# A change to a kernel

A Trainium2 kernel in raw Bass. Each change is traced through the code before it is run; then its result is given, and at the end why.

## The inputs

From the reference program:

~~~python
kernel_name = 'mk_prb_d1_jaxref_r4_4ffff2'
~~~

The reference program's inputs, by name, type and shape:

~~~text
L0_attn_x: float32 [16, 512, 256]
L0_attn_log_lambda: float32 [64]
L0_attn_B_w: float32 [64, 256]
L0_attn_C_w: float32 [256, 64]
L0_attn_D_skip: float32 [256]
L0_attn_ssm_norm_w: float32 [256]
L0_attn_ffn_norm_w: float32 [256]
L0_attn_w1: float32 [688, 256]
L0_attn_w2: float32 [256, 688]
L0_attn_w3: float32 [688, 256]
L0_ffn_gate_w: float32 [32, 256]
L0_ffn_gate_bias: float32 [32]
L0_ffn_w_gate: float32 [32, 128, 256]
L0_ffn_w_up: float32 [32, 128, 256]
L0_ffn_w_down: float32 [32, 256, 128]
L0_ffn_sh_gate: float32 [256, 256]
L0_ffn_sh_up: float32 [256, 256]
L0_ffn_sh_down: float32 [256, 256]
~~~

## The kernel

This version passes the check below. Parts that the changes do not touch are left out, as marked.

~~~python
from contextlib import ExitStack
import concourse.bass as bass
from concourse import mybir
P = 128
F32 = mybir.dt.float32
BF16 = mybir.dt.bfloat16
U32 = mybir.dt.uint32
ALU = mybir.AluOpType
ACT = mybir.ActivationFunctionType
AX_X = mybir.AxisListType.X
ds = bass.ds
D = 256
DC = D // P
N_STATE = 64
D_FF = 688
FT = -(-D_FF // P)
E = 32
NG = 8
EG = E // NG
TOP_GROUPS = 4
K = 8
INNER = 128
SHARED = 256
ROUTE_SCALE = 2.5
LN_EPS = 1e-5
RMS_EPS = 1e-6
ACCS = 4
ROW = D + 2
WEXP = 3 * D
GT = 4
G = GT * P
def is_(i, n):
    return isinstance(i, int) and i == n
class Steps:
    def __init__(self, eng, sem):
        self.eng, self.sem, self.base, self.n = eng, sem, 0, 0
    def done(self, ins):
        ins.then_inc(self.sem, 1)
        self.n += 1
    def wait(self):
        self.eng.wait_ge(self.sem, self.base + self.n)
    def enter(self, i, per):
        self.start = (self.base, self.n, per)
        self.base, self.n = self.base + self.n + i * per, 0
    def leave(self, count):
        base, n, per = self.start
        assert self.n == per, (self.n, per)
        self.base, self.n = base + n + count * per, 0
def build(nc, x, log_lambda, BT, CT, D_skip, ssm_w, ssm_w_col, ffn_w_col, w13T, w2T, gateT, gate_bias, wexp,
          shguT, shdT, out):
    T = x.shape[0]
    NT = T // P
    GROUPS = T // G
    NTILE = T * K // P + E
    NSLOT = NTILE * P
    PAIRS = NTILE // 2
    RING = 8
    CH = FT + SHARED // P
    TE_C = -(-NTILE // P)
    W = NT * E
    MAIN = GROUPS - 3
    FIRST = 1
    EARLY = 8
    BATCH = 11
    LAST = FIRST + -(-(2 * NT - EARLY) // BATCH)
    STAGED = 58
    CHUNK = 5
    FW = 2 * D
    UT = P * FW // D
    UNITS = MAIN * G // UT
    LOOP = 4
    assert LAST == MAIN - 1 == 3 + 2 * LOOP + 1 and GROUPS == 16 and PAIRS % RING == 0 and RING == CH
    assert STAGED % 2 == 0 and 2 * STAGED <= EARLY + (LAST - 1 - FIRST) * BATCH and BATCH * LOOP % 4 == 0
    assert all(CHUNK * (g - 1) <= min((EARLY + BATCH * (g - 1)) // 2, GT * (g + 2)) for g in range(FIRST + 1, LAST))
    sorted_rows = nc.dram_tensor("sorted_rows", [NSLOT + P, ROW], F32).ap()
    accs = [nc.dram_tensor(f"acc{a}", [T + P, D], F32).ap() for a in range(ACCS)]
    tile_expert_dram = nc.dram_tensor("tile_expert_dram", [P * TE_C], U32).ap()
    with ExitStack() as ctx:
        def sb(name, shape, dt=F32):
            return ctx.enter_context(nc.sbuf_tensor(name, shape, dt))
        def sem(name):
            return ctx.enter_context(nc.semaphore(name))
        big = sb("big", [P, E * WEXP])
        xs = big[:, 0:NT * D].rearrange("p (t d) -> p t d", d=D)
        tables = big[:, NT * D:NT * D + 3 * W].rearrange("p (k n) -> p k n", k=3)
        order_te = tables[:, 0, :].rearrange("p (t e) -> p t e", e=E)
        weight_te = tables[:, 1, :].rearrange("p (t e) -> p t e", e=E)
        slot_te = tables[:, 2, :].rearrange("p (t e) -> p t e", e=E)
        w13 = sb("w13", [P, 2, DC, D_FF])
        w2 = sb("w2", [P, FT, D])
        shgu = sb("shgu", [P, 2, DC, SHARED])
        shd = sb("shd", [P, SHARED // P, D])
        bT = sb("bT", [P, DC, N_STATE])
        cT = sb("cT", [N_STATE, D])
        gT = sb("gT", [P, DC, E])
        skip_w = sb("skip_w", [P, D])
        ssmw_row = sb("ssmw_row", [P, D])
        ssmw_col = sb("ssmw_col", [P, DC])
        ffnw_col = sb("ffnw_col", [P, DC])
        bias_row = sb("bias_row", [P, E])
        loglam = sb("loglam", [N_STATE, 1])
        lam = sb("lam", [N_STATE, 1])
        ident = sb("ident", [P, P])
        before = sb("before", [P, P], BF16)
        ones_bf = sb("ones_bf", [P, P], BF16)
# ... lines 106 to 114 left out
        pad_row = sb("pad_row", [P, ROW])
        pad_starts = sb("pad_starts", [P, E], U32)
        bn6 = sb("bn6", [P, 2, GT, 6])
        mv4 = sb("mv4", [P, 2, GT, 2])
        mv = sb("mv", [P, NT, 2])
        rstd = sb("rstd", [P, NT])
        nmr = sb("nmr", [P, NT])
        rinv = sb("rinv", [P, NT])
        ssz = sb("ssz", [P, GT])
        rz = sb("rz", [P, GT])
        te_u = sb("te_u", [P, TE_C], U32)
        te_row = sb("te_row", [1, P * TE_C], U32)
        ARENA = 13568
        arena = sb("arena", [P, ARENA])
        at = [0]
        def take(n):
            at[0] += n
            assert at[0] <= ARENA
            return arena[:, at[0] - n:at[0]]
        xn = take(GT * D).rearrange("p (t d) -> p t d", d=D)
        xT = take(DC * G).rearrange("p (c n) -> p c n", c=DC)
        bu = take(GT * N_STATE).rearrange("p (t n) -> p t n", n=N_STATE)
        hs = take(G)[0:N_STATE, :]
        lam_b = take(G)[0:N_STATE, :]
        x1 = take(GT * D).rearrange("p (t d) -> p t d", d=D)
        at_z = at[0]
        z = take(GT * D).rearrange("p (t d) -> p t d", d=D)
        at_zT = at[0]
        zT = take(DC * G).rearrange("p (c n) -> p c n", c=DC)
        at_h = at[0]
        h = take(CH * G).rearrange("p (f n) -> p f n", n=G)
        gate = [take(G) for _ in range(2)]
        at_part = at[0]
        part = [take(GT * D).rearrange("p (t d) -> p t d", d=D) for _ in range(2)]
        at[0] = at_h
        a0_xn = [take(GT * D).rearrange("p (t d) -> p t d", d=D) for _ in range(2)]
        a0_xT = [take(DC * G).rearrange("p (c n) -> p c n", c=DC) for _ in range(2)]
        a0_lT = [take(G)[0:E, :] for _ in range(2)]
        assert at[0] <= at_part
        spare = big[:, NT * D + 3 * W:]
        sel_et = spare[:, 0:W // 2].bitcast(BF16)
        restart_te = spare[:, W // 2:W].bitcast(BF16)
        restart_et = sb("restart_et", [P, 512], BF16)
        flat_stages = [st[:, :, :].rearrange("p k w -> p (k w)") for st in stages]
        work, sel = (st[:, 0:W] for st in flat_stages)
        logits, masked = tables[:, 0, :], tables[:, 0, :]
        scores = tables[:, 1, :]
        sc = tables[:, 2, :]
        repl = work
# ... lines 164 to 166 left out
        hi01, lo01, hi23, lo23 = (work[:, k * NT * NG:(k + 1) * NT * NG] for k in range(4))
        gs, rank, beats = (sel[:, k * NT * NG:(k + 1) * NT * NG] for k in range(3))
        gs_tg, rank_tg, beats_tg = (a.rearrange("p (t g) -> p t g", g=NG) for a in (gs, rank, beats))
        flat_meta = meta[:, :, :, :].rearrange("p a k e -> p (a k e)")
        ne, ntf, endt, base, nt_f, ones_e, full_f = (flat_meta[:, j * E:(j + 1) * E] for j in range(7))
        nt_u, full_u = nt_f.bitcast(U32), full_f.bitcast(U32)
        full = flat_meta[:, 7 * E:8 * E]
        den = flat_meta[:, 8 * E:8 * E + NT]
        te_cmp = sel[:, 0:TE_C * E].rearrange("p (c e) -> p c e", e=E)
        te_f = sel[:, TE_C * E:TE_C * E + TE_C]
        tile_i = sb("tile_i", [P, TE_C], U32)
        tile_f = sb("tile_f", [P, TE_C])
        max8 = sb("max8", [P, 2, GT * 2, K])
        rows = [st[:, 2 * ROW * j:2 * ROW * (j + 1)].rearrange("p (s w) -> p s w", w=ROW)
                for st in flat_stages for j in range(RING // 2)]
        at[0] = 0
        eg = [take(2 * INNER).rearrange("p (s i) -> p s i", i=INNER) for _ in range(2)]
        eh = [take(2 * INNER).rearrange("p (s i) -> p s i", i=INNER) for _ in range(2)]
        assert at[0] <= GT * D
        at[0] = at_z
        rT = [take(2 * D) for _ in range(2)]
        assert at[0] <= at_zT
        at[0] = at_h
        ey = [take(2 * D).rearrange("p (s d) -> p s d", d=D) for _ in range(RING)]
        ehT = [take(2 * P) for _ in range(2)]
        assert at[0] <= at_part
        at_big = [0]
        def take_big(n):
            at_big[0] += n
            return big[:, at_big[0] - n:at_big[0]]
        f_in = [[take_big(FW) for _ in range(ACCS)] for _ in range(4)]
        f_out = [take_big(FW) for _ in range(4)]
        f_tail = [[take_big(GT * D).rearrange("p (t d) -> p t d", d=D) for _ in range(ACCS)]
                  for _ in range(MAIN, GROUPS)]
        x_last = take_big(GT * D).rearrange("p (t d) -> p t d", d=D)
        assert at_big[0] <= E * WEXP
        ps = ctx.enter_context(nc.psum_tensor("ps", [P, 8, 512], F32))
        x_loaded = [sem(f"x_loaded{j}") for j in range(4)]
        router_loaded = sem("router_loaded")
        consts_loaded = sem("consts_loaded")
        consts_made = sem("consts_made")
        pool_step = sem("pool_step")
        dve_step = sem("dve_step")
        act_step = sem("act_step")
        var_ready = sem("var_ready")
        std_ready = sem("std_ready")
        nmr_ready = sem("nmr_ready")
        a0_xn_dve = sem("a0_xn_dve")
        a0_xn_act = sem("a0_xn_act")
        a0_xposed = sem("a0_xposed")
        a0_xT_ready = sem("a0_xT_ready")
# ... lines 218 to 236 left out
        te_stored = sem("te_stored")
        te_loaded = sem("te_loaded")
        lam_ready = sem("lam_ready")
        xn_ready = sem("xn_ready")
# ... lines 241 to 243 left out
        bu_scaled = sem("bu_scaled")
        buT_ready = sem("buT_ready")
        hs_ready = sem("hs_ready")
        y_ready = sem("y_ready")
        x1_ready = sem("x1_ready")
        rms_z_ready = sem("rms_z_ready")
        z_ready = sem("z_ready")
        zposed = sem("zposed")
        zT_ready = sem("zT_ready")
        gu_ready = sem("gu_ready")
        gate_ready = sem("gate_ready")
        h_made = sem("h_made")
        down_ready = sem("down_ready")
        part_ready = sem("part_ready")
        part_stored = [sem(f"part_stored{j}") for j in range(2)]
        stage_x = [sem(f"stage_x{j}") for j in range(4)]
        stage_meta = [sem(f"stage_meta{j}") for j in range(4)]
        scattered = [sem(f"scattered{j}") for j in range(4)]
        x_tail_loaded = sem("x_tail_loaded")
        x_last_loaded = sem("x_last_loaded")
        wexp_loaded = sem("wexp_loaded")
        rows_loaded = [sem(f"rows_loaded{j}") for j in range(RING)]
        rposed = sem("rposed")
        rT_ready = sem("rT_ready")
        egu_ready = sem("egu_ready")
        eg_ready = sem("eg_ready")
        eh_ready = sem("eh_ready")
        ehposed = sem("ehposed")
        ehT_ready = sem("ehT_ready")
        ey_ready = sem("ey_ready")
        ey_act = sem("ey_act")
        ey_dve = sem("ey_dve")
        ey_stored = [sem(f"ey_stored{j}") for j in range(RING)]
        f_loaded = [sem(f"f_loaded{j}") for j in range(4)]
        f_summed = [sem(f"f_summed{j}") for j in range(4)]
        f_tail_loaded = [sem(f"f_tail_loaded{g}") for g in range(MAIN, GROUPS)]
        f_stored = [sem(f"f_stored{j}") for j in range(4)]
        block = ctx.enter_context(nc.Block())
        CONSTS = 13
        WEXP_LOADS = (LAST - 2) + 1 + 8
        def f_rows(s):
            return P if s < CH - 1 else D_FF - (FT - 1) * P
        def scattered_half(g, s, at):
            if is_(g, FIRST):
                which = {s: [s - CH // 2] for s in range(CH // 2, CH)} | {CH: range(CH // 2, EARLY)}
            elif isinstance(g, int) and not FIRST < g <= LAST:
                which = {}
            elif is_(g, LAST):
                which = {0: [0], 1: [1], 2: [2, 3], 3: [4], 4: [5], 5: [6, 7], 6: [8], 7: [9, 10]}
            else:
                which = {s: [s] for s in range(CH)} | {CH: range(CH, BATCH)}
            tile, half = at
            return [(tile + (half + i) // 2, (half + i) // 2 % 2, (half + i) % 2) for i in which.get(s, [])
                    if not is_(g, LAST) or half + i < 2 * NT]
        F_STEPS = {MAIN: [2, 3, 5, 6, 7, CH, CH, CH], MAIN + 1: [*range(CH), CH], MAIN + 2: [*range(CH), CH]}
        assert sum(map(len, F_STEPS.values())) == UNITS
        def f_steps(g, s):
            if not isinstance(g, int) or g < MAIN:
                return []
            first = sum(len(F_STEPS[k]) for k in range(MAIN, g))
            return [first + i for i, at_s in enumerate(F_STEPS[g]) if at_s == s]
        def apart(eng, *waits):
            values = [v if isinstance(v, int) else eng.to_reg(v) for _, v in waits]
            eng.wait_ge(consts_made, 1)
            for (s, _), v in zip(waits, values):
                eng.wait_ge(s, v)
        def groups(eng, body, step=None, per=0):
            def at(g):
                return (0, EARLY + (g - FIRST - 1) * BATCH if g > FIRST else 0)
            for g in range(3):
                body(g, g % 2, at(g))
            with eng.Fori(0, 2) as it:
                if step:
                    step.enter(it, per)
                for j in range(LOOP):
                    body(LOOP * it + 3 + j, (3 + j) % 2, (it * (LOOP * BATCH // 2), at(3 + j)[1]))
                if step:
                    step.leave(2)
            for g in range(MAIN - 2, MAIN):
                body(g, g % 2, at(g))
        LEAD = 3
        def exists(g):
            return not isinstance(g, int) or 0 <= g < GROUPS
        def a0_groups(eng, body, step=None, per=0):
            for g in range(-LEAD, 4):
# ... lines 329 to 338 left out
        def x_of(g):
            if is_(g, GROUPS - 2):
                return x_tail[:, :, :]
            return x_last if is_(g, GROUPS - 1) else xs[:, ds(g * GT, GT), :]
        def first_apart(eng, count, body):
            body(0)
            with eng.Fori(1, count) as i:
                body(i)
        def pairs(eng, body):
            for n in range(1, RING):
                body(n, n)
            with eng.Fori(0, PAIRS // RING - 2) as it:
                for q in range(RING):
                    body(RING * it + RING + q, q)
            for q in range(RING):
                body(PAIRS - RING + q, q)
        def rank_bank(b):
            return [6, 2, 4, 6][b]
        def store_padding(eng, half, done):
            eng.wait_ge(starts_ready, 1)
            eng.wait_ge(padded, 16)
            with eng.Fori(0, E // 2) as e:
                start = eng.value_load(pad_starts[0:1, ds(e + half * (E // 2), 1)], min_val=0, max_val=NSLOT)
                eng.dma_start(sorted_rows[ds(start, P), :], pad_row[:, :]).then_inc(done, 16)
        @block.sync
        def _(sp):
            def load_x(it):
                for j in range(4):
                    if not is_(it, 0):
                        sp.wait_ge(x_loaded[j], 16 * it)
                    sp.dma_start(xs[:, ds((4 * it + j) * GT, GT), :],
                                 x[ds((4 * it + j) * G, G), :].rearrange("(t p) d -> p t d", p=P)
                                 ).then_inc(x_loaded[j], 16)
            load_x(0)
# ... lines 373 to 390 left out
            def zero_acc(a, g):
                sp.dma_start(accs[a][ds(g * G, G), :].rearrange("(t p) d -> p t d", p=P),
                             pad_row[:, 0:D].unsqueeze(1).to_broadcast([P, GT, D])).then_inc(accs_zeroed, 16)
            def zero_accs(g):
                for a in range(1, ACCS):
                    sp.wait_ge(h_made, CH * g + 2 * a)
                    zero_acc(a, g)
                if isinstance(g, int) and g < GROUPS - MAIN:
                    for a in range(ACCS):
                        zero_acc(a, MAIN + g)
            def turn_tile_experts():
                sp.wait_ge(te_ready, 1)
                sp.dma_start(tile_expert_dram.rearrange("(p c) -> p c", c=TE_C), te_u[:, :]).then_inc(te_stored, 16)
                sp.wait_ge(te_stored, 16)
                sp.dma_start(te_row[:, :], tile_expert_dram.rearrange("(a n) -> a n", a=1)).then_inc(te_loaded, 16)
            def load_wexp(lo, hi):
                sp.dma_start(big[:, lo:hi], wexp[:, lo:hi]).then_inc(wexp_loaded, 16)
            def store_part(g, par, _):
                if is_(g, 1):
                    store_padding(sp, 0, padded)
                zero_accs(g)
                if is_(g, LAST):
                    for first, n in ((0, STAGED), (STAGED, NT - STAGED)):
                        sp.wait_ge(stage_x[3], (first + n) // 2)
                        sp.wait_ge(stage_meta[3], (first + n) // 2)
                        load_wexp(max(first, (LAST - 2) * CHUNK) * D, (first + n) * D)
                        for k in range(3):
                            load_wexp(NT * D + k * W + first * E, NT * D + k * W + (first + n) * E)
                sp.wait_ge(part_ready, g + 1)
                sp.dma_start(accs[0][ds(g * G, G), :].rearrange("(t p) d -> p t d", p=P), part[par]
                             ).then_inc(part_stored[par], 16)
                if is_(g, 1):
                    turn_tile_experts()
                if is_(g, 2):
                    load_wexp(NT * D + 3 * W, E * WEXP)
                if not isinstance(g, int) or FIRST < g < LAST:
                    sp.wait_ge(stage_x[3], (CHUNK + 1) // 2 * (g - 1))
                    at = (g - 2) * CHUNK * D
                    sp.dma_start(big[:, ds(at, CHUNK * D)], wexp[:, ds(at, CHUNK * D)]).then_inc(wexp_loaded, 16)
            groups(sp, store_part)
            sp.dma_start(x_tail[:, :, :], x[(GROUPS - 2) * G:(GROUPS - 1) * G, :].rearrange("(t p) d -> p t d", p=P)
                         ).then_inc(x_tail_loaded, 16)
            for j in range(4):
                sp.wait_ge(scattered[j], 16 * (K // 2) * (NT // 2))
            def load_rows(it):
                for q in range(RING):
                    if not is_(it, 0):
                        sp.wait_ge(ey_stored[q], 32 * it)
                    sp.dma_start(rows[q], sorted_rows[ds((RING * it + q) * 2 * P, 2 * P), :]
                                 .rearrange("(s p) w -> p s w", p=P)).then_inc(rows_loaded[q], 16)
            first_apart(sp, PAIRS // RING, load_rows)
            for q in range(RING):
                sp.wait_ge(ey_stored[q], 32 * (PAIRS // RING))
            def load_sums(u):
                for a in range(ACCS):
                    sp.dma_start(f_in[u % 4][a], accs[a][u * UT:(u + 1) * UT, :].rearrange("(p k) d -> p (k d)", p=P)
                                 ).then_inc(f_loaded[u % 4], 16)
            def load_tail_sums(g):
                for a in range(ACCS):
                    sp.dma_start(f_tail[g - MAIN][a], accs[a][g * G:(g + 1) * G, :]
                                 .rearrange("(t p) d -> p t d", p=P)).then_inc(f_tail_loaded[g - MAIN], 16)
            def store_sums(u):
                sp.wait_ge(f_summed[u % 4], u // 4 + 1)
                sp.dma_start(out[u * UT:(u + 1) * UT, :].rearrange("(p k) d -> p (k d)", p=P), f_out[u % 4]
                             ).then_inc(f_stored[u % 4], 16)
                if u + 4 < UNITS:
                    load_sums(u + 4)
            for u in range(4):
                load_sums(u)
            sp.dma_start(x_last, x[(GROUPS - 1) * G:, :].rearrange("(t p) d -> p t d", p=P)
                         ).then_inc(x_last_loaded, 16)
            for g in range(MAIN, GROUPS):
                for s in range(CH + 1):
                    if s == 4:
                        load_tail_sums(g)
# ... lines 466 to 475 left out
        def _(pool):
            step = Steps(pool, pool_step)
            step.done(nc.gpsimd.memset(ident[:, :], 0.0))
            step.done(nc.gpsimd.memset(before[:, :], 1.0))
            nc.gpsimd.memset(ones_bf[:, :], 1.0)
# ... lines 481 to 489 left out
            step.wait()
            nc.gpsimd.affine_select(out=ident[:, :], in_=ident[:, :], compare_op=ALU.not_equal, fill=1.0, base=0,
                                    pattern=[[-1, P]], channel_multiplier=1)
            nc.gpsimd.affine_select(out=before[:, :], in_=before[:, :], compare_op=ALU.is_gt, fill=0.0, base=0,
# ... lines 494 to 501 left out
            def scatter_tiles(it):
                for j in range(4):
                    par, half = divmod(j, 2)
                    apart(pool, (stage_x[j], it + 1), (stage_meta[j], it + 1))
                    for k in range(K // 2 * half, K // 2 * (half + 1)):
                        pool.indirect_dma_start(
                            out=sorted_rows,
                            out_offset=bass.IndirectOffsetOnAxis(ap=stage_idx[par][:, k:k + 1], axis=0),
                            in_=stages[par][:, k, :], in_offset=None).then_inc(scattered[j], 16)
            first_apart(pool, NT // 2, scatter_tiles)
            pool.wait_ge(accs_zeroed, 16 * (ACCS + (ACCS - 1) * MAIN + ACCS * (GROUPS - MAIN)))
            for par in range(2):
                pool.wait_ge(part_stored[par], 16 * len(range(par, MAIN, 2)))
            def add_results(it):
                for q in range(RING):
                    waits = [(ey_act, RING * it + (q + 1)), (ey_dve, RING * it + (q + 1))]
                    if q >= 2:
                        waits.append((ey_stored[q - 2], 32 * it + 32))
                    elif not is_(it, 0):
                        waits.append((ey_stored[q + RING - 2], 32 * it))
                    apart(pool, *waits)
                    for s in range(2):
# ... lines 524 to 529 left out
        def _(act):
# ... lines 531 to 533 left out
            def a0_std(g):
                act.wait_ge(var_ready, g + 1)
                nc.scalar.activation(rstd[:, ds(g * GT, GT)], mv[:, ds(g * GT, GT), 1], ACT.Sqrt, bias=ln_eps[:, :]
                                     ).then_inc(std_ready, 1)
            def a0_normalise(g, par):
                apart(act, (nmr_ready, g + 1))
                for t in range(GT // 2, GT):
                    i = g * GT + t
                    last = nc.scalar.activation(a0_xn[par][:, t, :], xs[:, ds(i, 1), :].rearrange("p t d -> p (t d)"),
                                                ACT.Identity, bias=nmr[:, ds(i, 1)], scale=rstd[:, ds(i, 1)])
                last.then_inc(a0_xn_act, 1)
            def a0_copy(g, par):
                act.wait_ge(a0_xposed, g + 1)
                for c in range(DC):
                    last = nc.scalar.activation(a0_xT[par][:, c, :], ps[:, 2 * par + c, :], ACT.Copy)
                last.then_inc(a0_xT_ready, 1)
            def a0_copy_products(g, par):
                act.wait_ge(a0_products_ready, g + 1)
                nc.scalar.activation(a0_lT[par], ps[0:E, 4 + par, :], ACT.Copy).then_inc(a0_lT_ready, 1)
            def a0_keep_logits(g, par):
                act.wait_ge(a0_logits_ready, g + 1)
                nc.scalar.activation(logits[:, ds(g * GT * E, GT * E)], ps[:, 6 + par, 0:GT * E], ACT.Copy
                                     ).then_inc(logits_kept, 1)
# ... lines 557 to 571 left out
            def xT_copy(n):
                act.wait_ge(xposed, n + 1)
                for c in range(DC):
                    last = nc.scalar.activation(xT[:, c, :], ps[:, c, :], ACT.Copy)
                last.then_inc(xT_ready, 1)
            def rms_z(n):
                act.wait_ge(x1_ready, n + 1)
                for t in range(GT):
                    last = nc.scalar.activation(z[:, t, :], x1[:, t, :], ACT.Square, accum_out=ssz[:, t:t + 1])
                step.done(last)
                step.wait()
                nc.scalar.activation(ssz[:, :], ssz[:, :], ACT.Sqrt, bias=rms_eps[:, :], scale=1.0 / D
                                     ).then_inc(rms_z_ready, 1)
            def zT_copy(n):
                act.wait_ge(zposed, n + 1)
                for c in range(DC):
                    last = nc.scalar.activation(zT[:, c, :], ps[:, c, :], ACT.Copy)
                last.then_inc(zT_ready, 1)
            def gate_tile(g, s):
                act.wait_ge(gu_ready, CH * g + s + 1)
                if not is_(g, 0) or s >= 2:
                    act.wait_ge(h_made, CH * g + s - 1)
                m = f_rows(s)
                nc.scalar.activation(gate[s % 2][0:m, :], ps[0:m, 2 + 2 * (s % 2), :], ACT.Silu
                                     ).then_inc(gate_ready, 1)
            def stage_half(i, par, half):
                if isinstance(i, int) and i < 2:
                    act.wait_ge(routing_done, 1)
                else:
                    apart(act, (scattered[2 * par + half], 4 * K * (i - par)))
                nc.scalar.activation(stages[par][:, K // 2 * half:K // 2 * (half + 1), 0:D],
                                     xs[:, ds(i, 1), :].to_broadcast([P, K // 2, D]), ACT.Identity,
                                     bias=nmr[:, ds(i, 1)], scale=rstd[:, ds(i, 1)]
                                     ).then_inc(stage_x[2 * par + half], 1)
            def act_group(g, par, at=None):
                more = not is_(g, GROUPS - 1)
                for s in range(CH):
# ... lines 609 to 634 left out
            def rT_copy(n, par):
                act.wait_ge(rposed, n + 1)
                nc.scalar.activation(rT[par], ps[:, par, :], ACT.Copy).then_inc(rT_ready, 1)
            def e_gate(n, par):
                act.wait_ge(egu_ready, n + 1)
                nc.scalar.activation(
                    eg[par], ps[:, 2 + par, :].rearrange("p (s u i) -> p s u i", s=2, u=2)[:, :, 0, :], ACT.Silu
                ).then_inc(eg_ready, 1)
            def e_out(n, q):
                act.wait_ge(ey_ready, n + 1)
                nc.scalar.activation(ey[q][:, 0, :], ps[:, 6, 0:D], ACT.Copy, scale=rows[q][:, 0, D + 1:D + 2]
                                     ).then_inc(ey_act, 1)
            def act_pair(n, q):
                e_gate(n, q % 2)
                if not is_(n, PAIRS - 1):
                    rT_copy(n + 1, (q + 1) % 2)
                e_out(n - 1, (q + RING - 1) % RING)
# ... lines 652 to 659 left out
        def _(dve):
            step = Steps(dve, dve_step)
            tt, tsc = nc.vector.tensor_tensor, nc.vector.tensor_scalar
            def do(ins):
                step.done(ins)
                step.wait()
            def a0_stats(g, j):
# ... lines 667 to 674 left out
                do(last)
                nc.vector.tensor_copy(mv[:, ds(g * GT, GT), :], mv4[:, j % 2, :, :]).then_inc(var_ready, 1)
            def normalise(dst, src, g, tiles):
                for t in range(tiles):
                    i = g * GT + t
                    last = tsc(dst[:, t, :], src[:, t, :],
                               rstd[:, ds(i, 1)], nmr[:, ds(i, 1)], ALU.mult, ALU.add)
                return last
# ... lines 683 to 692 left out
            def dve_a0(g, j):
                if exists(g + 2):
                    a0_normalise(g + 2, j % 2)
                if exists(g + 3):
                    a0_stats(g + 3, (j + 3) % 4)
# ... lines 698 to 707 left out
            def r_groups():
                tt(gs, hi01, hi23, ALU.max)
                do(tt(lo01, lo01, lo23, ALU.max))
                do(tt(hi01, hi01, hi23, ALU.min))
                do(tt(hi01, hi01, lo01, ALU.max))
                do(tt(gs, gs, hi01, ALU.add))
                for g in range(NG):
                    last = nc.vector.memset(rank_tg[:, :, g:g + 1], float(NG - 1 - g))
                do(last)
            def r_ranks(s):
                do(tt(beats_tg[:, :, 0:NG - s], gs_tg[:, :, 0:NG - s], gs_tg[:, :, s:NG], ALU.is_ge))
                do(tt(rank_tg[:, :, s:NG], rank_tg[:, :, s:NG], beats_tg[:, :, 0:NG - s], ALU.add))
                do(tt(rank_tg[:, :, 0:NG - s], rank_tg[:, :, 0:NG - s], beats_tg[:, :, 0:NG - s], ALU.subtract))
            def r_mask():
                do(tsc(beats, rank, float(TOP_GROUPS), None, ALU.is_lt))
                do(tt(masked.rearrange("p (n j) -> p n j", j=EG), sc.rearrange("p (n j) -> p n j", j=EG),
                      beats.unsqueeze(2).to_broadcast([P, NT * NG, EG]), ALU.mult))
            def r_top8(s):
                for j in range(2 * GT):
                    last = nc.vector.max(max8[:, s % 2, j, :], masked_te[:, 2 * GT * s + j, :])
                do(last)
                for j in range(2 * GT):
                    t = 2 * GT * s + j
                    last = nc.vector.match_replace(repl_te[:, t, :], max8[:, s % 2, j, :], masked_te[:, t, :], -1e30)
                step.done(last)
            def r_select():
                step.wait()
                tt(sel, repl, masked, ALU.not_equal).then_inc(sel_ready, 1)
            def r_order():
                dve.wait_ge(sel_ready, 1)
                do(nc.vector.tensor_tensor_scan(work, restart_te, sel, 0.0, ALU.mult, ALU.add))
                do(nc.vector.scalar_tensor_tensor(order_te, sel_te, -101.0, work_te, ALU.mult, ALU.add))
# ... lines 740 to 762 left out
            def r_slot_table():
                do(tt(slot_te.rearrange("p t e -> p e t"), work.rearrange("p (e t) -> p e t", t=NT),
                      base.unsqueeze(2).to_broadcast([P, E, NT]), ALU.add))
            def r_weights():
                do(tt(weight_te, scores_te, sel_te, ALU.mult))
            def r_weight_sums():
                do(nc.vector.tensor_reduce(den, weight_te, AX_X, ALU.add))
                do(tsc(den, den, 1e-20, None, ALU.add))
                do(nc.vector.reciprocal(den, den))
                do(tsc(den, den, ROUTE_SCALE, None, ALU.mult))
            def r_weight_table():
                do(tt(weight_te, weight_te, den.unsqueeze(2).to_broadcast([P, NT, E]), ALU.mult))
            def r_tile_experts():
                do(nc.vector.tensor_copy(tile_f[:, :], tile_i[:, :]))
                do(tt(te_cmp, tile_f[:, :].unsqueeze(2).to_broadcast([P, TE_C, E]),
                      endt.unsqueeze(1).to_broadcast([P, TE_C, E]), ALU.is_ge))
                do(nc.vector.tensor_reduce(te_f, te_cmp, AX_X, ALU.add))
                do(tsc(te_f, te_f, float(E - 1), float(WEXP), ALU.min, ALU.mult))
                do(nc.vector.tensor_copy(te_u[:, :], te_f))
                dve.sem_inc(te_ready, 1)
# ... lines 783 to 811 left out
            def route_first():
                for b in range(4):
                    r_slots(b)
                r_bases()
            def route_late(g):
                if is_(g, 0):
                    for s in range(4, NT // (2 * GT)):
                        r_top8(s)
                    r_select()
                    r_order()
            def a1_norm(n):
                normalise(xn, x_of(n), n, GT).then_inc(xn_ready, 1)
            def bu_scale(n):
                dve.wait_ge(bu_ready, n + 1)
                tt(bu, ps[:, 0, 0:GT * N_STATE].rearrange("p (t n) -> p t n", n=N_STATE),
                   rinv[:, ds(n * GT, GT)].unsqueeze(2).to_broadcast([P, GT, N_STATE]), ALU.mult
                   ).then_inc(bu_scaled, 1)
            def scan(n):
                dve.wait_ge(buT_ready, n + 1)
                nc.vector.tensor_tensor_scan(hs, lam_b, ps[0:N_STATE, 1, :], 0.0, ALU.mult, ALU.add
                                             ).then_inc(hs_ready, 1)
# ... lines 833 to 846 left out
            def make_z(n):
                dve.wait_ge(rms_z_ready, n + 1)
                do(nc.vector.reciprocal(rz[:, :], ssz[:, :]))
                for t in range(GT):
                    last = tsc(z[:, t, :], x1[:, t, :], rz[:, t:t + 1], None, ALU.mult)
                last.then_inc(z_ready, 1)
            def h_tile(g, s):
                m = f_rows(s)
                dve.wait_ge(gate_ready, CH * g + s + 1)
                tt(h[0:m, s, :], gate[s % 2][0:m, :], ps[0:m, 3 + 2 * (s % 2), :], ALU.mult).then_inc(h_made, 1)
            def stage_meta_half(i, par, half):
                ks = slice(K // 2 * half, K // 2 * (half + 1))
# ... lines 859 to 873 left out
            def finish_part(g, par):
                dve.wait_ge(down_ready, g + 1)
                for b in range(2):
                    last = tt(part[par][:, 2 * b:2 * b + 2, :], part[par][:, 2 * b:2 * b + 2, :],
                              ps[:, 6 + b, :].rearrange("p (t d) -> p t d", d=D), ALU.add)
                last.then_inc(part_ready, 1)
            def sum_accs(u):
                y = f_in[u % 4]
                dve.wait_ge(f_loaded[u % 4], 16 * ACCS * (u // 4 + 1))
                tt(y[0], y[0], y[1], ALU.add)
                do(tt(y[2], y[2], y[3], ALU.add))
                if u >= 4:
                    dve.wait_ge(f_stored[u % 4], 16 * (u // 4))
                tt(f_out[u % 4], y[0], y[2], ALU.add).then_inc(f_summed[u % 4], 1)
            def sum_tail_accs(g):
                y = f_tail[g - MAIN]
                dve.wait_ge(f_tail_loaded[g - MAIN], 16 * ACCS)
                tt(y[0], y[0], y[1], ALU.add)
                do(tt(y[2], y[2], y[3], ALU.add))
                do(tt(y[0], y[0], y[2], ALU.add))
                do(tt(part[g % 2], part[g % 2], y[0], ALU.add))
            def dve_group(g, par, at=None):
                more = not is_(g, GROUPS - 1)
                if is_(g, MAIN):
                    dve.wait_ge(x_tail_loaded, 16)
                if is_(g, MAIN + 1):
                    dve.wait_ge(x_last_loaded, 16)
                if more:
                    a1_norm(g + 1)
                for s in range(CH):
                    if is_(g, MAIN):
                        dve.wait_ge(ey_stored[s], 32 * (PAIRS // RING))
                    if is_(g, 1) and s == 0:
                        route_first()
                    if not is_(g, 0) or s >= 2:
                        h_tile(g, s)
                    route(g, s)
                    for tile_half in scattered_half(g, s, at):
                        stage_meta_half(*tile_half)
                    for u in f_steps(g, s):
# ... lines 914 to 922 left out
                route_late(g)
                for tile_half in scattered_half(g, CH, at):
                    stage_meta_half(*tile_half)
                for u in f_steps(g, CH):
                    sum_accs(u)
                if isinstance(g, int) and g >= MAIN:
                    sum_tail_accs(g)
                finish_part(g, par)
# ... lines 931 to 933 left out
            dve.wait_ge(consts_loaded, 16 * CONSTS)
            for c in range(DC):
                last = tsc(bT[:, c, :], bT[:, c, :], ssmw_col[:, c:c + 1], None, ALU.mult)
            last.then_inc(bT_folded, 1)
            nc.vector.memset(lam_b, 1.0)
            do(tt(skip_w[:, :], skip_w[:, :], ssmw_row[:, :], ALU.mult))
            dve.wait_ge(rms_x_ready, 1)
            do(nc.vector.reciprocal(rinv[:, :], rinv[:, :]))
            bu_scale(0)
            dve.wait_ge(lam_ready, 1)
            do(tsc(lam_b, lam_b, lam[:, :], None, ALU.mult))
            scan(0)
            for c in range(DC):
                for m in range(2):
                    last = tsc(w13[:, m, c, :], w13[:, m, c, :], ffnw_col[:, c:c + 1], None, ALU.mult)
            last.then_inc(w13_folded, 1)
            make_x1(0, 0)
            h_tile(0, 0)
            h_tile(0, 1)
            make_z(0)
            groups(dve, dve_group, step, LOOP * (2 * BATCH + 3))
            def e_hidden(n, par):
                dve.wait_ge(eg_ready, n + 1)
                tt(eh[par], eg[par], ps[:, 2 + par, :].rearrange("p (s u i) -> p s u i", s=2, u=2)[:, :, 1, :],
                   ALU.mult).then_inc(eh_ready, 1)
            def e_out(n, q):
                dve.wait_ge(ey_ready, n + 1)
                tsc(ey[q][:, 1, :], ps[:, 7, 0:D], rows[q][:, 1, D + 1:D + 2], None, ALU.mult
                    ).then_inc(ey_dve, 1)
            def ehT_copy(n, par):
                dve.wait_ge(ehposed, n + 1)
                nc.vector.tensor_copy(ehT[par], ps[:, 4 + par, 0:2 * P]).then_inc(ehT_ready, 1)
            def dve_pair(n, q):
                e_hidden(n, q % 2)
                e_out(n - 1, (q + RING - 1) % RING)
                ehT_copy(n, q % 2)
            e_hidden(0, 0)
            ehT_copy(0, 0)
            pairs(dve, dve_pair)
            e_out(PAIRS - 1, RING - 1)
            for g in range(MAIN, GROUPS):
                dve_group(g, g % 2, (0, 0))
        @block.tensor
        def _(pe):
            mm, tp = nc.tensor.matmul, nc.tensor.transpose
            def a0_transpose(g, par):
                pe.wait_ge(a0_xn_dve, g + 1)
                pe.wait_ge(a0_xn_act, g + 1)
                for c in range(DC):
                    for t in range(GT):
                        last = tp(ps[:, 2 * par + c, t * P:(t + 1) * P], a0_xn[par][:, t, c * P:(c + 1) * P],
                                  ident[:, :])
                last.then_inc(a0_xposed, 1)
            def a0_router(g, par):
                pe.wait_ge(a0_xT_ready, g + 1)
                for c in range(DC):
                    last = mm(ps[0:E, 4 + par, :], gT[:, c, :], a0_xT[par][:, c, :], start=c == 0, stop=c == DC - 1)
                last.then_inc(a0_products_ready, 1)
            def a0_logits(g, par):
                apart(pe, (a0_lT_ready, g + 1))
                for t in range(GT):
                    last = tp(ps[:, 6 + par, t * E:(t + 1) * E], a0_lT[par][:, t * P:(t + 1) * P], ident[0:E, 0:E])
                last.then_inc(a0_logits_ready, 1)
            pe.wait_ge(consts_made, 1)
            pe.wait_ge(router_loaded, 16)
            def pe_a0(g, j):
                if exists(g + 1):
                    a0_transpose(g + 1, (j + 1) % 2)
                if exists(g):
                    a0_router(g, j % 2)
                if exists(g - 1):
                    a0_logits(g - 1, (j + 1) % 2)
            a0_groups(pe, pe_a0)
            a0_logits(GROUPS - 1, 1)
            def rank_product(b):
# ... lines 1009 to 1013 left out
                bank = rank_bank(b)
                mm(ps[:, bank, :], ones_bf[:, :], sel_et[:, 512 * b:512 * (b + 1)], start=True, stop=True)
                mm(ps[:, bank + 1, :], before[:, :], sel_et[:, 512 * b:512 * (b + 1)], start=True, stop=True
                   ).then_inc(ranks_ready, 1)
            def transpose_group(n, src, ready, posed):
                pe.wait_ge(ready, n + 1)
                for c in range(DC):
                    for t in range(GT):
                        last = tp(ps[:, c, t * P:(t + 1) * P], src[:, t, c * P:(c + 1) * P], ident[:, :])
                last.then_inc(posed, 1)
            def bu_product(n):
                pe.wait_ge(xT_ready, n + 1)
                for t in range(GT):
                    for c in range(DC):
                        last = mm(ps[:, 0, t * N_STATE:(t + 1) * N_STATE], xT[:, c, t * P:(t + 1) * P],
                                  bT[:, c, :], start=c == 0, stop=c == DC - 1)
                last.then_inc(bu_ready, 1)
            def bu_transpose(n):
                apart(pe, (bu_scaled, n + 1))
                for t in range(GT):
                    last = tp(ps[0:N_STATE, 1, t * P:(t + 1) * P], bu[:, t, :], ident[:, :])
                last.then_inc(buT_ready, 1)
            def y_product(n):
                pe.wait_ge(hs_ready, n + 1)
                for t in range(GT):
                    last = mm(ps[:, t // 2, (t % 2) * D:(t % 2 + 1) * D], hs[:, t * P:(t + 1) * P], cT[:, :],
                              start=True, stop=True)
                last.then_inc(y_ready, 1)
            def gu_product(g, s):
                if not is_(g, 0) or s >= 2:
                    pe.wait_ge(h_made, CH * g + s - 1)
                m = f_rows(s)
                src = xT if s < 2 else zT
                w = shgu if s < 2 else w13
                lo = P * (s if s < 2 else s - 2)
                for u in range(2):
                    for c in range(DC):
                        last = mm(ps[0:m, 2 + 2 * (s % 2) + u, :], w[:, u, c, lo:lo + m], src[:, c, :],
                                  start=c == 0, stop=c == DC - 1)
                last.then_inc(gu_ready, 1)
            def down_product(g):
                pe.wait_ge(h_made, CH * (g + 1) - 1)
                if not is_(g, 0):
                    pe.wait_ge(part_ready, g)
                for t in range(GT):
                    for s in range(CH):
                        m = f_rows(s)
                        if t == 0 and s == CH - 1:
                            pe.wait_ge(h_made, CH * (g + 1))
                        w = shd[:, s, :] if s < 2 else w2[0:m, s - 2, :]
                        last = mm(ps[:, 6 + t // 2, (t % 2) * D:(t % 2 + 1) * D], h[0:m, s, t * P:(t + 1) * P], w,
                                  start=s == 0, stop=s == CH - 1)
                last.then_inc(down_ready, 1)
            def pe_group(g, par, _=None):
                more = not is_(g, GROUPS - 1)
                for s in range(CH):
                    if is_(g, 1) and s == 0:
                        for b in range(4):
                            rank_product(b)
                    if is_(g, 1) and s < 2:
                        pe.wait_ge(ranks_used, 2 + s)
                    if not is_(g, 0) or s >= 2:
                        gu_product(g, s)
                    if s == 1:
# ... lines 1078 to 1083 left out
                        bu_transpose(g + 1)
                    if more and s == 4:
                        y_product(g + 1)
                down_product(g)
                if more:
                    transpose_group(g + 1, z, z_ready, zposed)
            transpose_group(0, xn, xn_ready, xposed)
            pe.wait_ge(bT_folded, 1)
            pe.wait_ge(consts_loaded, 16 * CONSTS)
            bu_product(0)
            gu_product(0, 0)
            bu_transpose(0)
            y_product(0)
            gu_product(0, 1)
            pe.wait_ge(w13_folded, 1)
            transpose_group(0, z, z_ready, zposed)
            groups(pe, pe_group)
            def r_transpose(n, q):
                pe.wait_ge(rows_loaded[q], 16 // RING * (n - q) + 16)
                for s in range(2):
                    for c in range(DC):
                        j = 2 * s + c
                        last = tp(ps[:, q % 2, j * P:(j + 1) * P], rows[q][:, s, c * P:(c + 1) * P], ident[:, :])
                last.then_inc(rposed, 1)
            def e_gu(n, par, offsets):
                pe.wait_ge(rT_ready, n + 1)
                for s in range(2):
                    for c in range(DC):
                        j = 2 * s + c
                        last = mm(ps[:, 2 + par, s * D:(s + 1) * D], rT[par][:, j * P:(j + 1) * P],
                                  big[:, ds(offsets[s] + c * D, D)], start=c == 0, stop=c == DC - 1)
                last.then_inc(egu_ready, 1)
            def e_transpose(n, par):
                pe.wait_ge(eh_ready, n + 1)
                for s in range(2):
                    last = tp(ps[:, 4 + par, s * P:(s + 1) * P], eh[par][:, s, :], ident[:, :])
                last.then_inc(ehposed, 1)
            def e_down(n, par, offsets):
                pe.wait_ge(ey_act, n)
                pe.wait_ge(ehT_ready, n + 1)
                for s in range(2):
                    last = mm(ps[:, 6 + s, 0:D], ehT[par][:, s * P:(s + 1) * P],
                              big[:, ds(offsets[s] + 2 * D, D)], start=True, stop=True)
                last.then_inc(ey_ready, 1)
            regs = [[pe.alloc_register(f"offset{j}_{k}") for k in range(4)] for j in range(3)]
            def load_offsets(n, first):
                for j in range(first, 3):
                    pe.load(regs[j], te_row[0:1, ds(2 * n + 4 * (j - first) - 4 * (1 - first), 4)])
            def offsets_of(j):
                return [pe.snap(regs[j // 2][2 * (j % 2) + s], min_val=0, max_val=(E - 1) * WEXP) for s in range(2)]
            def pe_pair(n, q):
                e_gu(n, q % 2, offsets_of(q % 4 + 2))
                if not is_(n, PAIRS - 1):
                    r_transpose(n + 1, (q + 1) % RING)
                e_down(n - 1, (q + 1) % 2, offsets_of(q % 4 + 1))
                if q % 4 == 3 and not is_(n, PAIRS - 1):
                    load_offsets(n + 1, 0)
                e_transpose(n, q % 2)
            pe.wait_ge(te_loaded, 16)
            pe.wait_ge(zT_ready, MAIN + 1)
            r_transpose(0, 0)
            pe.wait_ge(wexp_loaded, 16 * WEXP_LOADS)
            load_offsets(0, 1)
            e_gu(0, 0, offsets_of(2))
            r_transpose(1, 1)
            e_transpose(0, 0)
            pairs(pe, pe_pair)
            e_down(PAIRS - 1, 1, offsets_of(5))
            for g in range(MAIN, GROUPS):
                pe_group(g, g % 2)
def kernel(**inputs):
    import numpy as np
    import concourse.bacc as bacc
    from concourse.bass_utils import run_bass_kernel_spmd
    a = {k.replace("L0_attn_", "").replace("L0_ffn_", "f_"): np.asarray(v) for k, v in inputs.items()}
    def split(m):
        return m.reshape(-1, P, m.shape[1]).transpose(1, 0, 2)
    gu = np.concatenate([a["f_w_gate"], a["f_w_up"]], axis=1).transpose(2, 0, 1)
    gu = gu.reshape(DC, P, E, 2 * INNER).transpose(1, 2, 0, 3).reshape(P, E, DC * 2 * INNER)
    wexp = np.concatenate([gu, a["f_w_down"].transpose(2, 0, 1)], axis=2).reshape(P, E * WEXP)
    arrays = {
        "x": a["x"].reshape(-1, D),
        "log_lambda": a["log_lambda"],
        "BT": split(a["B_w"].T),
        "CT": a["C_w"].T,
        "D_skip": a["D_skip"],
        "ssm_w": a["ssm_norm_w"],
        "ssm_w_col": a["ssm_norm_w"].reshape(DC, P).T,
        "ffn_w_col": a["ffn_norm_w"].reshape(DC, P).T,
        "w13T": np.stack([split(a["w1"].T), split(a["w3"].T)], axis=1),
        "w2T": a["w2"].T,
# ... lines 1175 to 1182 left out
    args = [nc.dram_tensor(k, v.shape, mybir.dt.from_np(v.dtype), kind="ExternalInput").ap()
            for k, v in arrays.items()]
    out = nc.dram_tensor("out", arrays["in_x"].shape, F32, kind="ExternalOutput").ap()
# ... lines 1186 to 1189 left out
~~~

## The check

Each version is built for the chip and then run in the instruction-level simulator with its race detector on. The run must end, and the outputs must be finite and agree with the reference within bounds. A version can fail by a data race, a semaphore race, a deadlock, NaN or inf, wrong values, a read of memory that it has not written, or a refusal by the build. The simulator fills memory that was never written with NaN and refuses most reads of bytes that still belong to an earlier tile.

## Change 1, to the kernel above

~~~diff
--- before.py
+++ after.py
@@ -136,6 +136,7 @@
         bu = take(GT * N_STATE).rearrange("p (t n) -> p t n", n=N_STATE)
         hs = take(G)[0:N_STATE, :]
         lam_b = take(G)[0:N_STATE, :]
+        at_x1 = at[0]
         x1 = take(GT * D).rearrange("p (t d) -> p t d", d=D)
         at_z = at[0]
         z = take(GT * D).rearrange("p (t d) -> p t d", d=D)
@@ -188,8 +189,11 @@
         assert at[0] <= at_zT
         at[0] = at_h
         ey = [take(2 * D).rearrange("p (s d) -> p s d", d=D) for _ in range(RING)]
-        ehT = [take(2 * P) for _ in range(2)]
+        wgu = [take(4 * INNER * 2).rearrange("p (s w) -> p s w", s=2)]
         assert at[0] <= at_part
+        at[0] = at_x1
+        wgu.append(take(4 * INNER * 2).rearrange("p (s w) -> p s w", s=2))
+        assert at[0] <= at_z
         at_big = [0]
         def take_big(n):
             at_big[0] += n
@@ -265,11 +269,10 @@
         rows_loaded = [sem(f"rows_loaded{j}") for j in range(RING)]
         rposed = sem("rposed")
         rT_ready = sem("rT_ready")
+        wgu_ready = sem("wgu_ready")
         egu_ready = sem("egu_ready")
         eg_ready = sem("eg_ready")
         eh_ready = sem("eh_ready")
-        ehposed = sem("ehposed")
-        ehT_ready = sem("ehT_ready")
         ey_ready = sem("ey_ready")
         ey_act = sem("ey_act")
         ey_dve = sem("ey_dve")
@@ -427,9 +430,9 @@
                     sp.wait_ge(stage_x[3], (CHUNK + 1) // 2 * (g - 1))
                     at = (g - 2) * CHUNK * D
                     sp.dma_start(big[:, ds(at, CHUNK * D)], wexp[:, ds(at, CHUNK * D)]).then_inc(wexp_loaded, 16)
-            groups(sp, store_part)
             sp.dma_start(x_tail[:, :, :], x[(GROUPS - 2) * G:(GROUPS - 1) * G, :].rearrange("(t p) d -> p t d", p=P)
                          ).then_inc(x_tail_loaded, 16)
+            groups(sp, store_part)
             for j in range(4):
                 sp.wait_ge(scattered[j], 16 * (K // 2) * (NT // 2))
             def load_rows(it):
@@ -960,15 +963,26 @@
                 dve.wait_ge(ey_ready, n + 1)
                 tsc(ey[q][:, 1, :], ps[:, 7, 0:D], rows[q][:, 1, D + 1:D + 2], None, ALU.mult
                     ).then_inc(ey_dve, 1)
-            def ehT_copy(n, par):
-                dve.wait_ge(ehposed, n + 1)
-                nc.vector.tensor_copy(ehT[par], ps[:, 4 + par, 0:2 * P]).then_inc(ehT_ready, 1)
+            offsets = [dve.alloc_register(f"dve_offset{k}") for k in range(4)]
+            def copy_weights(n, q):
+                if q % 2 == 0:
+                    dve.load(offsets, te_row[0:1, ds(2 * n, 4)])
+                for s in range(2):
+                    at = dve.snap(offsets[2 * (q % 2) + s], min_val=0, max_val=(E - 1) * WEXP)
+                    last = nc.vector.tensor_copy(wgu[q % 2][:, s, :], big[:, ds(at, 4 * INNER)])
+                last.then_inc(wgu_ready, 1)
             def dve_pair(n, q):
+                if not is_(n, PAIRS - 1):
+                    copy_weights(n + 1, (q + 1) % RING)
                 e_hidden(n, q % 2)
                 e_out(n - 1, (q + RING - 1) % RING)
-                ehT_copy(n, q % 2)
+            dve.wait_ge(te_loaded, 16)
+            dve.wait_ge(wexp_loaded, 16 * WEXP_LOADS)
+            dve.wait_ge(h_made, CH * MAIN)
+            dve.wait_ge(z_ready, MAIN + 1)
+            copy_weights(0, 0)
+            copy_weights(1, 1)
             e_hidden(0, 0)
-            ehT_copy(0, 0)
             pairs(dve, dve_pair)
             e_out(PAIRS - 1, RING - 1)
             for g in range(MAIN, GROUPS):
@@ -1105,25 +1119,24 @@
                         j = 2 * s + c
                         last = tp(ps[:, q % 2, j * P:(j + 1) * P], rows[q][:, s, c * P:(c + 1) * P], ident[:, :])
                 last.then_inc(rposed, 1)
-            def e_gu(n, par, offsets):
+            def e_gu(n, par):
                 pe.wait_ge(rT_ready, n + 1)
+                pe.wait_ge(wgu_ready, n + 1)
                 for s in range(2):
-                    for c in range(DC):
-                        j = 2 * s + c
-                        last = mm(ps[:, 2 + par, s * D:(s + 1) * D], rT[par][:, j * P:(j + 1) * P],
-                                  big[:, ds(offsets[s] + c * D, D)], start=c == 0, stop=c == DC - 1)
+                    for u in range(2):
+                        for c in range(DC):
+                            at = (2 * c + u) * INNER
+                            last = mm(ps[:, 2 + par, (2 * s + u) * P:(2 * s + u + 1) * P],
+                                      wgu[par][:, s, at:at + INNER], rT[par][:, (2 * s + c) * P:(2 * s + c + 1) * P],
+                                      start=c == 0, stop=c == DC - 1)
                 last.then_inc(egu_ready, 1)
-            def e_transpose(n, par):
+            def e_down(n, par, offsets):
+                pe.wait_ge(ey_act, n)
+                pe.wait_ge(ey_dve, n)
                 pe.wait_ge(eh_ready, n + 1)
                 for s in range(2):
-                    last = tp(ps[:, 4 + par, s * P:(s + 1) * P], eh[par][:, s, :], ident[:, :])
-                last.then_inc(ehposed, 1)
-            def e_down(n, par, offsets):
-                pe.wait_ge(ey_act, n)
-                pe.wait_ge(ehT_ready, n + 1)
-                for s in range(2):
-                    last = mm(ps[:, 6 + s, 0:D], ehT[par][:, s * P:(s + 1) * P],
-                              big[:, ds(offsets[s] + 2 * D, D)], start=True, stop=True)
+                    last = mm(ps[:, 6 + s, 0:D], eh[par][:, s, :], big[:, ds(offsets[s] + 2 * D, D)],
+                              start=True, stop=True)
                 last.then_inc(ey_ready, 1)
             regs = [[pe.alloc_register(f"offset{j}_{k}") for k in range(4)] for j in range(3)]
             def load_offsets(n, first):
@@ -1132,21 +1145,19 @@
             def offsets_of(j):
                 return [pe.snap(regs[j // 2][2 * (j % 2) + s], min_val=0, max_val=(E - 1) * WEXP) for s in range(2)]
             def pe_pair(n, q):
-                e_gu(n, q % 2, offsets_of(q % 4 + 2))
+                e_gu(n, q % 2)
                 if not is_(n, PAIRS - 1):
                     r_transpose(n + 1, (q + 1) % RING)
                 e_down(n - 1, (q + 1) % 2, offsets_of(q % 4 + 1))
                 if q % 4 == 3 and not is_(n, PAIRS - 1):
                     load_offsets(n + 1, 0)
-                e_transpose(n, q % 2)
             pe.wait_ge(te_loaded, 16)
             pe.wait_ge(zT_ready, MAIN + 1)
             r_transpose(0, 0)
             pe.wait_ge(wexp_loaded, 16 * WEXP_LOADS)
             load_offsets(0, 1)
-            e_gu(0, 0, offsets_of(2))
+            e_gu(0, 0)
             r_transpose(1, 1)
-            e_transpose(0, 0)
             pairs(pe, pe_pair)
             e_down(PAIRS - 1, 1, offsets_of(5))
             for g in range(MAIN, GROUPS):
~~~

### Trace

1. Hunks in order.
 - `at_x1 = at[0]` records the arena offset of `x1`.
 - `ehT` goes. `wgu[0]` takes 1024 floats after the eight `ey` slots, and `wgu[1]` takes 1024 at `at_x1`.
 - Semaphores: `wgu_ready` is added; `ehposed` and `ehT_ready` are removed.
 - The SP load of `x_tail` moves ahead of `groups(sp, store_part)`.
 - DVE: `ehT_copy` is replaced by `copy_weights`, with four registers and four new waits.
 - PE: `e_gu` makes weights stationary and writes banks 2 and 3. `e_transpose` (banks 4 and 5) goes. `e_down` reads `eh` and adds a wait on `ey_dve`.

2. Space. FT = 6, so CH = RING = 8. `h` is 8·512 = 4096 floats and the two `gate` tiles are 1024, so `at_part = at_h + 5120`. `ey` is 8·512 = 4096 and `wgu[0]` is 1024, also 5120, so the assert holds with equality. `wgu[0]` lies exactly on `gate[0]` and `gate[1]`. `x1` runs from 3328 to 4352 = `at_z`, and `wgu[1]` fills it exactly.

3. Does the algebra hold? Per expert, the host packs 512 floats as (c, u·128 + i), then 256 of down weights. `at = (2*c + u) * INNER` selects chunk c and half u. The stationary operand is [d, inner] and the moving one is `rT` [d, token], so columns `(2s+u)*P` hold [inner, token]. `e_gate` and `e_hidden` view the bank as `(s u i)`, with i now the token. `eh[par][:, s, :]` is [inner, token], which is what `e_down` needs as stationary; the product is [token, D], and the per-token scale in `e_out` still fits. Four accumulation groups share one bank, one after another. The Trainium skill's PSUM page says `first_mm` clears bits, not data, so completed groups keep their sums. Values agree.

4. Register indices on DVE. T = 8192, NTILE = 544, PAIRS = 272. `copy_weights(0,0)` loads `te_row[0:4]`; `copy_weights(1,1)` uses entries 2 and 3. In trip n=1, `copy_weights(2,2)` loads [4:8]. At n=7, `copy_weights(8,0)` loads [16:20], and the first trip of the loop uses its upper half for pair 9. At n=270, `copy_weights(271,7)` uses registers loaded for 270 from [540:544], inside 640. n=271 skips. The largest offset is 31·768 + 512 = 24320, under 24576. Each use snaps afresh, as a rewritten register needs.

5. PE offsets. At q%4==0, `regs` hold pairs n−2 to n+3, so `offsets_of(q%4+1)` is pair n−1. For n=1 it is index 2, which `load_offsets(0,1)` filled with pair 0. The last, index 5, is pair 271. These lines only lose a user.

6. Who writes the sources before the first copy? DVE waits `te_loaded` 16 and `wexp_loaded` 16·19 (LAST = 12; 10+1+8 loads). SP issues all of them by group 12, on conditions that DVE and ACT meet during their groups. So `te_row` and all of `big` have landed and no cycle arises.

7. Is `wgu[0]` free at the first copy? `gate` is written by ACT and read by `h_tile`. `dve.wait_ge(h_made, CH * MAIN)` = 104 covers every `h_tile` of groups 0 to 12, each after its `gate_ready`. The next `gate_tile(13,0)` waits on `gu_ready` from PE after the pairs; the PE queue completes matmuls in order, so the reads of `wgu[0]` are over by then.

8. Is `wgu[1]` free? `x1` of group 13 is read by ACT in `rms_z`, whose squares finish before the `rms_z_ready` increment, and by `make_z`, which raises `z_ready`. DVE waits `z_ready` 14. A late use of `x1` in the omitted lines of `make_x1`, `dve_group` or `act_group` cannot be seen; the printed `finish_part` uses `part`, not `x1`. The next writer, `make_x1(14)`, is on DVE after `e_out(271)`, which waited `ey_ready` 272, so PE is past `e_gu(271)`.

9. Steady state of `wgu`. In `dve_pair(n)`, `copy_weights(n+1)` overwrites the slot read by `e_gu(n-1)`, and it comes before `e_hidden(n)`. Is that too early? The preceding trip ran `e_hidden(n-1)`, whose wait `eg_ready >= n` follows ACT's wait on `egu_ready >= n`. At n=1 the copy for pair 2 follows `e_hidden(0,0)`. The slot is clear.

10. `eh` now lives until `e_down`. `e_hidden(n)` rewrites the slot that `e_down(n-2)` read; `e_out(n-2)` in trip n−1 waited `ey_ready >= n-1`. That protects it. At the end `a1_norm(14)` writes `xn` over `eh`, after the wait on `ey_ready` 272.

11. The removed `e_transpose` carried PE's wait on `eh_ready`. Is bank 2+par still protected? `e_gu(n)` rewrites the bank read by `e_gate(n-2)` and `e_hidden(n-2)`. `pe_pair(n-1)` contains `e_down(n-2)`, waiting `eh_ready >= n-1`, which implies both reads. For n=2 that is `eh_ready >= 1`. The same chain orders `e_gate(n)`'s write of `eg` after `e_hidden(n-2)`'s read. For n=0 and 1, `down_product(12)` waited `h_made` 104, so earlier readers are finished.

12. The removed `ehT_ready` also implied DVE was done with bank 7. The new `pe.wait_ge(ey_dve, n)` replaces it, and `ey_act` covers bank 6. At n=0, `eh_ready >= 1` comes after `finish_part(12)` in DVE's queue. No collision appears.

13. Deadlock? PE trip n needs `wgu_ready` n+1 and `eh_ready` n, both from DVE trip n−1, and `ey_dve` n−1, also from trip n−1. DVE trip n needs `eg_ready` n+1 after `e_gu(n)`, and `ey_ready` n from `e_down(n-1)`. ACT needs `rposed` n+2, which PE raises before `e_down(n-1)`. No back edge forms. At the end PE's `e_down(271)` and DVE's `e_out` match.

14. `x_tail` is now written during the groups. Its declaration is left out. It is indexed `x_tail[:, :, :]`, as the separate `sb` tensors are, while views such as `x_last` are used bare. The printed reader is `x_of(14)`, first reached in group 13 after `x_tail_loaded`. No printed line uses its bytes earlier; an alias in omitted lines stays unseen.

15. Later reuse of `big` by `f_in` waits for all `ey_stored`, downstream of the last copy through `wgu_ready`, `e_gu` and `e_down`. DVE's new reads are ordered.

16. Operands: fp32 SBUF to SBUF copies of [128, 512], and 128×128 stationary operands with N = 128 into PSUM. All start at partition 0 and are legal.

17. Weighing: no printed line gives a fault. The riskiest new access is `copy_weights(1,1)` over `x1`, closed by `dve.wait_ge(z_ready, MAIN + 1)`; next is the early `x_tail` load, resting on it being separate memory. The forecast is a pass.

Verdict before the run: it passes the check (chance of passing: 85 in 100).

### Result

The version passed the check.

## Why change 1 passed

A near version failed with a data race:

~~~text
RaceCondition: Single-core race (core 0)
WRITE(arena) without proper synchronization with prior op READ(arena) which is DVE instruction #1591, but this WRITE is only synchronized with DVE instructions through #1590.
Prior Instruction I-6049 : DVE TensorScalarPtr wait:S[dve_step]>=445 out=[dt.float32@arena_set+4352:[[13568, 128], [1, 256]]] in=[dt.float32@arena_set+3328:[[13568, 128], [1, 256]], dt.float32@rz_set:[[4, 128], [1, 1]]] op0=AluOpType.mult reverse0=False op1=AluOpType.bypass reverse1=False apply_transpose=False is_tensor_scalar_addr=False is_scalar_tensor_tensor=False is_tensor_tensor_scan=False negate_second_output=False 
[cut]
~~~

From that version to this one:

~~~diff
--- before.py
+++ after.py
@@ -979,4 +979,6 @@
             dve.wait_ge(te_loaded, 16)
             dve.wait_ge(wexp_loaded, 16 * WEXP_LOADS)
+            dve.wait_ge(h_made, CH * MAIN)
+            dve.wait_ge(z_ready, MAIN + 1)
             copy_weights(0, 0)
             copy_weights(1, 1)
~~~

The place most easily broken is the first `copy_weights`. `wgu[1]` lies exactly on `x1` (arena 3328 to 4352) and `wgu[0]` on the two `gate` tiles. The last printed readers there are `make_z` for group 13 and `h_tile` for group 12, both on DVE itself.

The near version lacked two waits. Its message names the prior read: a `TensorScalarPtr` reading `arena_set+3328` with `rz_set` and writing `arena_set+4352`. That is a `make_z` multiply, `tsc(z[:, t, :], x1[:, t, :], rz[:, t:t + 1], ...)` with t = 0. The writer is cut off; likely the `copy_weights(1, 1)` copy into `wgu[1]`. The write was synchronized with DVE only through #1590, the read being #1591.

If that copy is the writer, the checker does not count queue order on DVE as ordering a write after an earlier read; a wait or an explicit drain must. `dve.wait_ge(z_ready, MAIN + 1)` supplies it: `make_z` increments `z_ready` on its last multiply. `dve.wait_ge(h_made, CH * MAIN)` states the same for `gate`, but by the printed code that order already held: `finish_part(12)` waits `down_ready` 13, which PE raises only after its own wait on `h_made` 104. So the `z_ready` wait is the one that answers the message; no run lacking only the other is shown.

Later reuse is closed by `e_hidden`'s wait on `eg_ready`, which follows `e_gu`. The Vector engine page measures stale same-engine read-after-write.

On a chip. No chip run of this version is shown, and a pass in the simulator leaves that open.

The trace in hindsight. The forecast was right. Step 8 decided it, naming the `z_ready` wait; step 7 named the `h_made` wait without noting that `finish_part(12)` already implies it; step 9 closed the steady state. Recounted: 8·512 + 1024 = 5120, 8·13 = 104, 10+1+8 = 19 loads, `z_ready` 14, NTILE 544, PAIRS 272, largest offset 24320. The N = 128 of step 16 is that of `e_gu` alone; `e_down` has N = 256. Steps 8 and 14 left `make_x1`, `dve_group`, `act_group` and the declaration of `x_tail` open as unprinted; the pass settles, for the simulator, that no late reader of `x1` and no alias of `x_tail` conflicts. Step 13 also leans on the partly printed `act_pair` caller order; the run ended, so no deadlock.

To carry over. When a change lays a new buffer over bytes that the same engine read earlier, look for a semaphore wait covering the last of those reads before the first write; the checker here did not accept queue order on DVE as one.
